# A change to a kernel

A Trainium2 kernel in Tile for eight cores. Each change is traced through the code before it is run; then its result is given, and at the end why.

## The inputs

From the reference program:

~~~python
kernel_name = 'mk_conv_attn_hybrid_d2_conv_nhwc768_r4_b21587'
~~~

The reference program's inputs, by name, type and shape, before any split over the cores:

~~~text
x: bfloat16 [16, 16, 16, 192]
L0_conv_W1: bfloat16 [48, 192]
L0_conv_b1: bfloat16 [48]
L0_conv_W2: bfloat16 [192, 48]
L0_conv_b2: bfloat16 [192]
L1_attn_Wq: bfloat16 [192, 192]
L1_attn_bq: bfloat16 [192]
L1_attn_Wk: bfloat16 [192, 16]
L1_attn_bk: bfloat16 [16]
L1_attn_Wv: bfloat16 [192, 16]
L1_attn_bv: bfloat16 [16]
L1_ffn_gate_w: bfloat16 [8, 192]
L1_ffn_gate_bank: bfloat16 [8, 192, 384]
L1_ffn_up_bank: bfloat16 [8, 192, 384]
L1_ffn_down_bank: bfloat16 [8, 384, 192]
~~~

## The kernel

This version passes the check below.

~~~python
import ml_dtypes
import numpy as np
import concourse.bass as bass
from concourse import mybir
from concourse.libnrt import PhysicalAddress, get_dma_mask_from_physical, logical_to_physical_core_id
F32 = mybir.dt.float32
BF16 = mybir.dt.bfloat16
F16 = mybir.dt.float16
ACT = mybir.ActivationFunctionType
ALU = mybir.AluOpType
AX = mybir.AxisListType
def input_shard_spec():
    return {"x": (("core_a", "core_b", "hbm"), None, None, None)}
def _lowpass():
    n, line = 16, 4
    k = np.arange(n)
    f = np.exp(-2j * np.pi * np.outer(k, k) / n)
    keep = np.zeros(n)
    keep[n // 2 - line:n // 2 + line] = 1.0
    keep = np.fft.ifftshift(keep)
    a = np.conj(f) @ np.diag(keep) @ f / n
    return np.real(np.kron(a, a))
def _consts():
    p = _lowpass()
    order = np.arange(256).reshape(128, 2)
    pt = np.zeros((128, 2, 2, 128), np.float32)
    for j in range(2):
        for jo in range(2):
            pt[:, j, jo, :] = p[np.ix_(order[:, jo], order[:, j])].T
    return np.eye(128, dtype=np.float32).astype(ml_dtypes.bfloat16), pt.reshape(128, 512).astype(np.float16)
def kernel(tc, ins, outs):
    nc = tc.nc
    out = outs[0][:, :, :, :]
    x = ins["x"][:, :, :, :].rearrange("i h w c -> i (h w) c")
    c1_np, c2_np = _consts()
    c1_d = nc.inline_tensor(c1_np, "c_first")
    c2_d = nc.inline_tensor(c2_np, "c_second")
    PE, DVE, ACTE = mybir.EngineType.PE, mybir.EngineType.DVE, mybir.EngineType.Activation
    with (
        tc.sbuf_pool(name="cst", bufs=1) as cst,
        tc.sbuf_pool(name="wrk", bufs=2) as wrk,
        tc.sbuf_pool(name="hid", bufs=4) as hid,
        tc.psum_pool(name="ps", bufs=8) as ps,
    ):
        xt = [cst.tile([128, 416], BF16, name=f"xt{i}") for i in range(2)]
        c1 = cst.tile([128, 128], BF16, name="c1")
        pm = cst.tile([128, 2, 256], F16, name="pm")
        w1g = cst.tile([128, 256], BF16, name="w1g")
        gwn = cst.tile([128, 256], BF16, name="gwn")
        b1r = cst.tile([128, 48], BF16, name="b1r")
        w1t = cst.tile([128, 2, 48], BF16, name="w1t")
        gwt = cst.tile([128, 2, 8], BF16, name="gwt")
        w2n = cst.tile([128, 2, 128], BF16, name="w2n")
        bvb = cst.tile([128, 16], BF16, name="bvb")
        ext = cst.tile([128, 3, 192], BF16, name="ext")
        wvx = cst.tile([128, 3, 16], BF16, name="wvx")
        wa = [cst.tile([128, 8, 384], BF16, name=f"w_{n}_a") for n in ("g", "u")]
        wt = cst.tile([128, 8, 384], BF16, name="w_tail")
        wd = cst.tile([128, 8, 3, 192], BF16, name="w_d")
        g = [cst.tile([128, 2, 128], BF16, name=f"g{i}") for i in range(2)]
        inv = [cst.tile([128, 256], BF16, name=f"inv{i}") for i in range(2)]
        xn = [cst.tile([128, 2, 256], F16, name=f"xn{i}") for i in range(2)]
        scr = cst.tile([128, 2], F32, name="scr")
        pos = cst.tile([128, 128], BF16, name="pos")
        neg = cst.tile([128, 128], BF16, name="neg")
        half = cst.tile([128, 2], F32, name="half")
        idh = cst.tile([128, 128], F16, name="idh")
        csn = cst.tile([128, 16], F32, name="csn")
        ident = c1[:]
        zed = cst.tile([128, 512], BF16, name="zed")
        with tc.manual_schedule(engines={PE, DVE, ACTE, mybir.EngineType.Pool, mybir.EngineType.SP}):
            nc.vector.memset(zed[:], 0.0)
            nc.vector.memset(wvx[:], 0.0)
            nc.vector.memset(w2n[:], 0.0)
            nc.vector.memset(b1r[:], 0.0)
            nc.vector.memset(w1g[:], 0.0)
            nc.vector.memset(scr[:], 0.0)
            nc.vector.memset(gwn[:], 0.0)
            nc.sync.dma_start(out=xt[0][:, 0:384], in_=x[0].rearrange("(p j) c -> p (j c)", j=2))
            nc.scalar.dma_start(out=c1[:], in_=c1_d[:, :])
            nc.sync.dma_start(out=w1g[0:48, 0:192], in_=ins["L0_conv_W1"][:, :])
            nc.scalar.dma_start(out=b1r[0:1, :], in_=ins["L0_conv_b1"][:].unsqueeze(0))
            nc.scalar.dma_start(out=pm[:], in_=c2_d[:, :].rearrange("p (j t) -> p j t", j=2))
            nc.scalar.activation(scr[:, 1:2], scr[:, 0:1], ACT.Gelu)
            nc.gpsimd.dma_start(out=wvx[0:96, 0:2, :], in_=ins["L1_attn_Wv"][:, :].rearrange("(k p) d -> p k d", k=2))
            nc.sync.dma_start(out=w2n[0:96, :, 0:48], in_=ins["L0_conv_W2"][:, :].rearrange("(k p) d -> p k d", k=2))
            nc.gpsimd.dma_start(out=w2n[0:96, :, 64:65], in_=ins["L0_conv_b2"][:].rearrange("(k p) -> p k", k=2).unsqueeze(2))
            nc.sync.dma_start(out=xt[1][:, 0:384], in_=x[1].rearrange("(p j) c -> p (j c)", j=2))
            nc.gpsimd.dma_start(out=gwn[0:8, 0:192], in_=ins["L1_ffn_gate_w"][:, :])
            nc.gpsimd.dma_start(out=bvb[:], in_=ins["L1_attn_bv"][:].partition_broadcast(128))
            gb, ub, db = (ins[f"L1_ffn_{n}_bank"][:, :, :] for n in ("gate", "up", "down"))
            for e0, e1 in ((0, 1), (1, 2), (2, 4), (4, 6), (6, 8)):
                for k, bank in enumerate((gb, ub)):
                    nc.sync.dma_start(out=wa[k][:, e0:e1, :], in_=bank[e0:e1, 0:128, :].rearrange("e c h -> c e h"))
                    nc.sync.dma_start(out=wt[64 * k:64 * k + 64, e0:e1, :], in_=bank[e0:e1, 128:192, :].rearrange("e c h -> c e h"))
                nc.sync.dma_start(out=wd[:, e0:e1], in_=db[e0:e1].rearrange("e (p b) c -> p e b c", b=3))
            nc.vector.memset(pos[:], 1.0)
            nc.vector.memset(w1t[:], 0.0)
            nc.vector.memset(ext[:, 0:2, :], 0.0)
            for i in range(2):
                nc.vector.memset(xt[i][:, 384:416], 0.0)
            nc.vector.memset(g[0][:], 0.0)
            nc.vector.memset(inv[0][:], 0.0)
            nc.vector.memset(inv[0][64:65, :], 1.0)
            nc.vector.memset(half[:], -0.5)
            nc.vector.memset(neg[:], -1.0)
            nc.gpsimd.memset(g[1][:], 0.0)
            nc.gpsimd.memset(inv[1][:], 0.0)
            nc.gpsimd.memset(inv[1][64:65, :], 1.0)
        def bank_(dt=F32, cols=512):
            return ps.tile([128, cols], dt, name="bk", tag="bk")
        def aux_(dt=F32, cols=512):
            return bank_(dt, cols)
        def warm(n, cols=512):
            pz = aux_()
            for _ in range(n):
                nc.tensor.matmul(pz[:, 0:cols], lhsT=zed[:, 0:128], rhs=zed[:, 0:cols], start=True, stop=True, skip_group_check=True)
        xtt = [cst.tile([128, 2, 256], BF16, name=f"xtt{i}") for i in range(2)]
        t1 = [cst.tile([128, 2, 192], F32, name=f"t1_{i}") for i in range(2)]
        xnt = [cst.tile([128, 2, 256], F16, name=f"xnt{i}") for i in range(2)]
        wgt = [cst.tile([128, 2, 8], F32, name=f"wgt{i}") for i in range(2)]
        def prep_a():
            pw = bank_(BF16, 1024)
            for k in range(2):
                nc.tensor.transpose(pw[:, k * 128:(k + 1) * 128], w1g[:, k * 96:k * 96 + 128], ident)
            nc.vector.tensor_copy(w1t[0:96, :, :], pw[0:96, 0:256].rearrange("p (k m) -> p k m", k=2)[:, :, 0:48])
        def prep_b():
            for k in range(2):
                nc.vector.tensor_copy(ext[0:96, k, k * 96:(k + 1) * 96], c1[0:96, 0:96])
            nc.vector.tensor_copy(idh[:], ident)
        def prep_c():
            pw = bank_(BF16, 1024)
            for k in range(2):
                nc.tensor.transpose(pw[:, k * 128:(k + 1) * 128], w2n[:, k, :], ident)
            nc.vector.tensor_copy(ext[:, 2, :].rearrange("p (k c) -> p k c", k=2), pw[:, 0:256].rearrange("p (k c) -> p k c", k=2)[:, :, 0:96])
            pr = bank_()
            for k in range(2):
                nc.tensor.matmul(pr[:, 0:16], lhsT=w2n[:, k, :], rhs=wvx[:, k, :], start=(k == 0), stop=(k == 1), skip_group_check=True)
            for k in range(2):
                nc.tensor.matmul(pr[:, 16:32], lhsT=neg[:], rhs=wvx[:, k, :], start=False, stop=(k == 1), skip_group_check=True)
            nc.vector.tensor_copy(wvx[:, 2, :], pr[:, 0:16])
            nc.vector.tensor_copy(csn[:], pr[:, 16:32])
        def prep_d():
            pw = aux_(BF16, 1024)
            for k in range(2):
                nc.tensor.transpose(pw[:, k * 128:(k + 1) * 128], gwn[:, k * 128:(k + 1) * 128], ident)
            nc.vector.tensor_copy(gwt[:], pw[:, 0:256].rearrange("p (k m) -> p k m", k=2)[:, :, 0:8])
        def front(i):
            for k in range(2):
                px = bank_(BF16, 1024)
                for j in range(2):
                    c0 = j * 192 + k * 96
                    nc.tensor.transpose(px[:, j * 128:(j + 1) * 128], xt[i][:, c0:c0 + 128], ident)
                if i == 0 and k == 0:
                    nc.vector.tensor_copy(xtt[i][:, k, :], px[:, 0:256])
                else:
                    nc.scalar.activation(xtt[i][:, k, :], px[:, 0:256], ACT.Copy)
            yield "xtt"
            pg = bank_()
            for j in range(2):
                for k in range(2):
                    nc.tensor.matmul(pg[:, j * 48:(j + 1) * 48], lhsT=xtt[i][:, k, j * 128:(j + 1) * 128], rhs=w1t[:, k, :], start=(j == 0 and k == 0), stop=False, skip_group_check=True)
                nc.tensor.matmul(pg[:, j * 48:(j + 1) * 48], lhsT=pos[:], rhs=b1r[:], start=False, stop=True, skip_group_check=True)
            nc.scalar.activation(g[i][:, :, 0:48], pg[:, 0:96].rearrange("p (j d) -> p j d", j=2), ACT.Gelu)
            yield "gelu"
            pt = ps.tile([128, 2, 208], F32, name="pt", tag="bk")
            for j in range(2):
                for k in range(2):
                    nc.tensor.matmul(pt[:, j, 0:192], lhsT=xtt[i][:, k, j * 128:(j + 1) * 128], rhs=ext[:, k, :], start=(j == 0 and k == 0), stop=False, skip_group_check=True)
            yield "tx"
            pv = bank_()
            for j in range(2):
                nc.tensor.matmul(pv[:, 0:256], lhsT=g[i][:, j, :], rhs=pm[:, j, :], start=(j == 0), stop=(j == 1))
            nc.scalar.activation(inv[i][0:48, :], pv[0:48, 0:256], ACT.Abs)
            yield "inv"
            for j in range(2):
                for k in range(2):
                    nc.tensor.matmul(pt[:, j, 192:208], lhsT=xtt[i][:, k, j * 128:(j + 1) * 128], rhs=wvx[:, k, :], start=False, stop=False, skip_group_check=True)
            for j in range(2):
                iv = inv[i][:, j * 128:(j + 1) * 128]
                nc.tensor.matmul(pt[:, j, 0:192], lhsT=iv, rhs=ext[:, 2, :], start=False, stop=True, skip_group_check=True)
                nc.tensor.matmul(pt[:, j, 192:208], lhsT=iv, rhs=wvx[:, 2, :], start=False, stop=True, skip_group_check=True)
            yield "t"
            mv = [wrk.tile([128, 2, 2], F32, name=f"mv{k}") for k in range(2)]
            rs = [wrk.tile([128, 2], F32, name=f"rs{k}") for k in range(2)]
            vc = wrk.tile([128, 2, 16], F32, name="vc")
            vs = wrk.tile([128, 2, 16], F32, name="vs")
            def stats(k, j, src, eps=True):
                st = wrk.tile([128, 6], F32, name=f"st{k}{j}")
                nc.vector.bn_stats(st[:], src)
                nc.vector.bn_aggr(mv[k][:, j, :], st[:])
                if eps:
                    nc.vector.tensor_scalar(rs[k][:, j:j + 1], mv[k][:, j, 1:2], 1e-5, None, op0=ALU.add)
                    nc.gpsimd.tensor_tensor(rs[k][:, j:j + 1], rs[k][:, j:j + 1], half[:, 0:1], op=ALU.pow)
            def heads(ap):
                return ap.rearrange("p (n d) -> p n d", d=16)
            def vsum(j):
                nc.vector.scalar_tensor_tensor(vs[:, j, :], in0=vc[:, j, :], scalar=rs[0][:, j:j + 1], in1=bvb[:], op0=ALU.mult, op1=ALU.add)
            def resid(j):
                nc.vector.tensor_add(heads(t1[i][:, j, :]), heads(pt[:, j, 0:192]), vs[:, j, :].unsqueeze(1).broadcast_to([128, 12, 16]))
            def norm(j):
                o = nc.vector.tensor_scalar(xn[i][:, j, 0:192], t1[i][:, j, :], mv[1][:, j, 0:1], rs[1][:, j:j + 1], op0=ALU.subtract, op1=ALU.mult)
                nc.vector.tensor_copy(xn[i][:, j, 192:256], xn[i][:, j, 128:192])
                return o
            if i == 0:
                for j in range(2):
                    stats(0, j, pt[:, j, 0:192])
                for j in range(2):
                    nc.vector.scalar_tensor_tensor(vc[:, j, :], in0=csn[:], scalar=mv[0][:, j, 0:1], in1=pt[:, j, 192:208], op0=ALU.mult, op1=ALU.add)
                yield "ln0"
                vsum(0)
                resid(0)
                st = [wrk.tile([128, 6], F32, name=f"sl{j}") for j in range(2)]
                nc.vector.bn_stats(st[0][:], t1[i][:, 0, :])
                vsum(1)
                nc.vector.bn_aggr(mv[1][:, 0, :], st[0][:])
                resid(1)
                nc.vector.tensor_scalar(rs[1][:, 0:1], mv[1][:, 0, 1:2], 1e-5, None, op0=ALU.add)
                nc.gpsimd.tensor_tensor(rs[1][:, 0:1], rs[1][:, 0:1], half[:, 0:1], op=ALU.pow)
                stats(1, 1, t1[i][:, 1, :])
                for j in range(2):
                    last = norm(j)
            else:
                ts = cst.tile([128, 2, 208], F32, name="ts")
                nc.scalar.activation(ts[:], pt[:], ACT.Copy)
                yield "ts"
                b2 = [128, 2, 16]
                for j in range(2):
                    stats(0, j, ts[:, j, 0:192], eps=False)
                nc.gpsimd.tensor_scalar(rs[0][:], mv[0][:, :, 1], 1e-5, None, op0=ALU.add)
                nc.gpsimd.tensor_tensor(rs[0][:], rs[0][:], half[:], op=ALU.pow)
                nc.gpsimd.tensor_mul(vc[:], csn[:].unsqueeze(1).broadcast_to(b2), mv[0][:, :, 0:1].broadcast_to(b2))
                nc.gpsimd.tensor_add(vc[:], vc[:], ts[:, :, 192:208])
                nc.gpsimd.tensor_mul(vs[:], vc[:], rs[0][:].unsqueeze(2).broadcast_to(b2))
                nc.gpsimd.tensor_add(vs[:], vs[:], bvb[:].unsqueeze(1).broadcast_to(b2))
                for j in range(2):
                    nc.gpsimd.tensor_add(heads(t1[i][:, j, :]), heads(ts[:, j, 0:192]), vs[:, j, :].unsqueeze(1).broadcast_to([128, 12, 16]))
                yield "ln1"
                for j in range(2):
                    stats(1, j, t1[i][:, j, :], eps=False)
                nc.gpsimd.tensor_scalar(rs[1][:], mv[1][:, :, 1], 1e-5, None, op0=ALU.add)
                nc.gpsimd.tensor_tensor(rs[1][:], rs[1][:], half[:], op=ALU.pow)
                yield "ln2"
                for j in range(2):
                    last = norm(j)
            px = [bank_(F16, 1024) if i == 0 else aux_(F16, 1024) for k in range(2)]
            yield last
            for j in range(2):
                for k in range(2):
                    nc.tensor.transpose(px[k][:, j * 128:(j + 1) * 128], xn[i][:, j, k * 128:(k + 1) * 128], idh[:])
                if i == 0 and j == 0:
                    warm(1)
            if i == 0:
                nc.vector.tensor_copy(xnt[i][:, 0, :], px[0][:, 0:256])
            else:
                nc.scalar.activation(xnt[i][:, 0, :], px[0][:, 0:256], ACT.Copy)
            nc.scalar.activation(xnt[i][:, 1, :], px[1][:, 0:256], ACT.Copy)
            yield "xn"
            pl = aux_()
            for j in range(2):
                for k in range(2):
                    nc.tensor.matmul(pl[:, j * 8:(j + 1) * 8], lhsT=xnt[i][:, k, j * 128:(j + 1) * 128], rhs=gwt[:, k, :], start=(j == 0 and k == 0), stop=(k == 1), skip_group_check=True)
            yield "logits"
            lg = wrk.tile([128, 2, 8], F32, name="lg")
            nc.vector.tensor_copy(lg[:], pl[:, 0:16].rearrange("p (j e) -> p j e", j=2))
            b8 = [128, 2, 8]
            mx = wrk.tile(b8, F32, name="mx")
            for j in range(2):
                nc.vector.max(mx[:, j, :], lg[:, j, :])
            d = wrk.tile(b8, F32, name="d")
            nc.vector.tensor_sub(d[:], mx[:, :, 0:1].broadcast_to(b8), lg[:])
            th = wrk.tile(b8, F32, name="th")
            nc.scalar.activation(th[:], d[:], ACT.Tanh, scale=0.5)
            me = wrk.tile(b8, F32, name="me")
            nc.vector.tensor_tensor(me[:], lg[:], mx[:, :, 1:2].broadcast_to(b8), op=ALU.is_ge)
            nc.vector.tensor_scalar(th[:], th[:], 1.0, None, op0=ALU.add)
            ee = wrk.tile(b8, F32, name="ee")
            nc.vector.reciprocal(ee[:], th[:])
            nc.vector.tensor_scalar(ee[:], ee[:], 2.0, -1.0, op0=ALU.mult, op1=ALU.add)
            s12 = wrk.tile([128, 2], F32, name="s12")
            zz = wrk.tile([128, 2], F32, name="zz")
            nc.vector.tensor_mul(me[:], me[:], ee[:])
            nc.vector.reduce_sum(zz[:], ee[:], axis=AX.X)
            nc.vector.reduce_sum(s12[:], me[:], axis=AX.X)
            nc.vector.scalar_tensor_tensor(s12[:], in0=zz[:], scalar=1e-8, in1=s12[:], op0=ALU.mult, op1=ALU.add)
            nc.vector.reciprocal(s12[:], s12[:])
            nc.vector.tensor_mul(wgt[i][:], me[:], s12[:].unsqueeze(2).broadcast_to(b8))
            yield "router"
        every = cst.tile([128, 8, 2, 2, 192], BF16, name="every")
        t2 = [cst.tile([128, 2, 192], BF16, name=f"t2_{i}") for i in range(2)]
        def gate_up(i, e0, **hooks):
            blocks = [(e0 + q, b) for q in range(2) for b in range(3)]
            pa = [bank_() for _ in range(6)]
            for n, (e, b) in enumerate(blocks):
                m, sl = n // 2, slice((n % 2) * 256, (n % 2) * 256 + 256)
                for k in range(2):
                    r = slice(64 * k, 64 * k + 64)
                    nc.tensor.matmul(pa[2 * m + k][:, sl], lhsT=wt[r, e, b::3], rhs=xnt[i][r, 1, :], start=(n % 2 == 0), stop=False, skip_group_check=True)
            hooks.get("tails", list)()
            hs = []
            for m in range(3):
                for k in range(2):
                    for n in (2 * m, 2 * m + 1):
                        e, b = blocks[n]
                        nc.tensor.matmul(pa[2 * m + k][:, (n % 2) * 256:(n % 2) * 256 + 256], lhsT=wa[k][:, e, b::3], rhs=xnt[i][:, 0, :], start=False, stop=True, skip_group_check=True)
                s = hid.tile([128, 512], BF16, name="s")
                nc.scalar.activation(s[:], pa[2 * m][:], ACT.Silu)
                h = hid.tile([128, 2, 256], BF16, name="h", bufs=7)
                nc.vector.tensor_mul(h[:].rearrange("p b t -> p (b t)"), pa[2 * m + 1][:], s[:])
                hs += [h[:, 0, :], h[:, 1, :]]
                hooks.get(f"m{m}", list)()
            return hs
        def down(i, e, hs):
            y = ps.tile([128, 2, 192], F32, name="y", tag="bk")
            for b in range(3):
                for j in range(2):
                    nc.tensor.matmul(y[:, j, :], lhsT=hs[b][:, j * 128:(j + 1) * 128], rhs=wd[:, e, b, :], start=(b == 0 and j == 0), stop=(b == 2), skip_group_check=True)
            if i == 1 and e % 2 == 0:
                for j in range(2):
                    nc.vector.scalar_tensor_tensor(t1[i][:, j, :], in0=y[:, j, :], scalar=wgt[i][:, j, e:e + 1], in1=t1[i][:, j, :], op0=ALU.mult, op1=ALU.add)
            else:
                yw = hid.tile([128, 2, 192], F32, name="yw")
                for j in range(2):
                    nc.scalar.activation(yw[:, j, :], y[:, j, :], ACT.Copy, scale=wgt[i][:, j, e:e + 1])
                dst = t2[i] if e == 7 else t1[i]
                (nc.gpsimd if i == 0 else nc.vector).tensor_add(dst[:], yw[:], t1[i][:])
        def down_last(i, e0, hs):
            for q in range(2):
                for j in range(2):
                    e = e0 + q
                    y = bank_()
                    for b in range(3):
                        nc.tensor.matmul(y[:, 0:192], lhsT=hs[3 * q + b][:, j * 128:(j + 1) * 128], rhs=wd[:, e, b, :], start=(b == 0), stop=(b == 2))
                    dst = t2[i] if q else t1[i]
                    nc.vector.scalar_tensor_tensor(dst[:, j, :], in0=y[:, 0:192], scalar=wgt[i][:, j, e:e + 1], in1=t1[i][:, j, :], op0=ALU.mult, op1=ALU.add)
        fr = [front(0), front(1)]
        def go(i, upto):
            for s in fr[i]:
                if s == upto or (upto == "xl" and not isinstance(s, str)):
                    return s
        with tc.manual_schedule(engines={PE, ACTE, DVE, mybir.EngineType.Pool}):
            warm(6)
            prep_b()
            go(0, "xtt")
            prep_a()
            warm(1)
            go(0, "gelu")
            go(0, "tx")
            go(0, "inv")
            prep_c()
            go(0, "t")
            prep_d()
            go(0, "ln0")
            go(1, "xtt")
            go(1, "gelu")
            nc.scalar.activation(scr[:, 1:2], g[1][:, 0, 0:1], ACT.Silu)
            go(1, "tx")
            go(1, "inv")
            warm(6)
            go(0, "xl")
            go(0, "xn")
            go(1, "t")
            go(1, "ts")
            go(1, "ln1")
            pairs = [(i, e) for i in range(2) for e in range(0, 8, 2)]
            prev = None
            for n, (i, e) in enumerate(pairs):
                if prev:
                    (pi, pe), ph = prev
                if n + 1 == len(pairs):
                    hs = gate_up(i, e, tails=lambda: down(pi, pe, ph[0:3]), m1=lambda: down(pi, pe + 1, ph[3:6]))
                    prev = (i, e), hs
                    break
                hs = gate_up(i, e, **({"tails": lambda: go(n // 4, "logits")} if n in (0, 4) else {}))
                if prev:
                    down(pi, pe, ph[0:3])
                    if n == 3:
                        go(1, "xn")
                    down(pi, pe + 1, ph[3:6])
                if n in (0, 4):
                    go(n // 4, "router")
                if n == 1:
                    go(1, "ln2")
                if n == 2:
                    go(1, "xl")
                prev = (i, e), hs
            down_last(*prev[0], prev[1])
        out_v = out.rearrange("(r i) h w c -> i r (h w) c", i=2).rearrange("i r (p j) c -> i p r j c", j=2)
        with tc.collective(replica_groups=[list(range(8))], shared_outs=[every[:]], sems=2) as cc:
            for i in range(2):
                for arm in tc.SwitchCoreId([mybir.EngineType.Pool], n=128):
                    rank = arm.logical % 8
                    root = logical_to_physical_core_id(arm.logical - rank)
                    mask = get_dma_mask_from_physical(arm.pa.phys, root)
                    pa = PhysicalAddress.from_phys(root)
                    if rank:
                        cc.remote_dma(every[:, rank, i].rearrange("p j c -> p (j c)"), t2[i][:].rearrange("p j c -> p (j c)"), remote_sem=cc.sems[i], dma_engine_mask=mask, pid=pa.pnc, routing_id=pa.rid)
                    else:
                        if i == 0:
                            cc.wait_entry_barrier(synchronizes=[every[:]])
                        total = 0
                        for r in range(1, 8):
                            total += bin(get_dma_mask_from_physical(logical_to_physical_core_id(arm.logical + r), root)).count("1")
                        cc.wait_inc(cc.sems[i], total, acquire=[every[:, 1:8, i]])
                for arm in tc.SwitchCoreId([mybir.EngineType.SP], n=128):
                    if arm.logical % 8 == 0:
                        nc.sync.dma_start(out=out_v[i, :, 0], in_=t2[i][:])
                        for r0, r1 in ((1, 5), (5, 8)):
                            nc.sync.dma_start(out=out_v[i, :, r0:r1], in_=every[:, r0:r1, i])
~~~

## The check

Each version is built for the chip and then run in the instruction-level simulator with its race detector on. The run must end, and the outputs must be finite and agree with the reference within bounds. A version can fail by a data race, a semaphore race, a deadlock, NaN or inf, wrong values, a read of memory that it has not written, or a refusal by the build. The simulator fills memory that was never written with NaN and refuses most reads of bytes that still belong to an earlier tile. Tile gives a tile its slot at its first write; tiles of one tag take their slots in the order in which the code first writes them, while other ready work may be reordered; a deadlock over slots is found when the kernel is built.

## Change 1, to the kernel above

~~~diff
--- before.py
+++ after.py
@@ -65,15 +65,16 @@
         neg = cst.tile([128, 128], BF16, name="neg")
         half = cst.tile([128, 2], F32, name="half")
         idh = cst.tile([128, 128], F16, name="idh")
+        eps = cst.tile([128, 1], F32, name="eps")
         csn = cst.tile([128, 16], F32, name="csn")
         ident = c1[:]
         zed = cst.tile([128, 512], BF16, name="zed")
         with tc.manual_schedule(engines={PE, DVE, ACTE, mybir.EngineType.Pool, mybir.EngineType.SP}):
+            nc.vector.memset(w1g[:], 0.0)
+            nc.vector.memset(b1r[:], 0.0)
+            nc.vector.memset(wvx[:], 0.0)
             nc.vector.memset(zed[:], 0.0)
-            nc.vector.memset(wvx[:], 0.0)
             nc.vector.memset(w2n[:], 0.0)
-            nc.vector.memset(b1r[:], 0.0)
-            nc.vector.memset(w1g[:], 0.0)
             nc.vector.memset(scr[:], 0.0)
             nc.vector.memset(gwn[:], 0.0)
             nc.sync.dma_start(out=xt[0][:, 0:384], in_=x[0].rearrange("(p j) c -> p (j c)", j=2))
@@ -104,6 +105,7 @@
             nc.vector.memset(inv[0][64:65, :], 1.0)
             nc.vector.memset(half[:], -0.5)
             nc.vector.memset(neg[:], -1.0)
+            nc.vector.memset(eps[:], 1e-5)
             nc.gpsimd.memset(g[1][:], 0.0)
             nc.gpsimd.memset(inv[1][:], 0.0)
             nc.gpsimd.memset(inv[1][64:65, :], 1.0)
@@ -161,25 +163,36 @@
                 for k in range(2):
                     nc.tensor.matmul(pg[:, j * 48:(j + 1) * 48], lhsT=xtt[i][:, k, j * 128:(j + 1) * 128], rhs=w1t[:, k, :], start=(j == 0 and k == 0), stop=False, skip_group_check=True)
                 nc.tensor.matmul(pg[:, j * 48:(j + 1) * 48], lhsT=pos[:], rhs=b1r[:], start=False, stop=True, skip_group_check=True)
+            if i == 0:
+                pt = [ps.tile([128, 208], F32, name="pt", tag="bk")[:] for _ in range(2)]
+            else:
+                both = ps.tile([128, 2, 208], F32, name="pt", tag="bk")
+                pt = [both[:, j, :] for j in range(2)]
+            def vraw():
+                for j in range(2):
+                    for k in range(2):
+                        nc.tensor.matmul(pt[j][:, 192:208], lhsT=xtt[i][:, k, j * 128:(j + 1) * 128], rhs=wvx[:, k, :], start=False, stop=False, skip_group_check=True)
+            for j in range(2):
+                for k in range(2):
+                    nc.tensor.matmul(pt[j][:, 0:192], lhsT=xtt[i][:, k, j * 128:(j + 1) * 128], rhs=ext[:, k, :], start=(k == 0 and (i == 0 or j == 0)), stop=False, skip_group_check=True)
+            if i == 1:
+                vraw()
+            yield "tx"
             nc.scalar.activation(g[i][:, :, 0:48], pg[:, 0:96].rearrange("p (j d) -> p j d", j=2), ACT.Gelu)
             yield "gelu"
-            pt = ps.tile([128, 2, 208], F32, name="pt", tag="bk")
-            for j in range(2):
-                for k in range(2):
-                    nc.tensor.matmul(pt[:, j, 0:192], lhsT=xtt[i][:, k, j * 128:(j + 1) * 128], rhs=ext[:, k, :], start=(j == 0 and k == 0), stop=False, skip_group_check=True)
-            yield "tx"
             pv = bank_()
             for j in range(2):
                 nc.tensor.matmul(pv[:, 0:256], lhsT=g[i][:, j, :], rhs=pm[:, j, :], start=(j == 0), stop=(j == 1))
+            yield "inv_mm"
             nc.scalar.activation(inv[i][0:48, :], pv[0:48, 0:256], ACT.Abs)
             yield "inv"
-            for j in range(2):
-                for k in range(2):
-                    nc.tensor.matmul(pt[:, j, 192:208], lhsT=xtt[i][:, k, j * 128:(j + 1) * 128], rhs=wvx[:, k, :], start=False, stop=False, skip_group_check=True)
+            if i == 0:
+                vraw()
+            yield "tv"
             for j in range(2):
                 iv = inv[i][:, j * 128:(j + 1) * 128]
-                nc.tensor.matmul(pt[:, j, 0:192], lhsT=iv, rhs=ext[:, 2, :], start=False, stop=True, skip_group_check=True)
-                nc.tensor.matmul(pt[:, j, 192:208], lhsT=iv, rhs=wvx[:, 2, :], start=False, stop=True, skip_group_check=True)
+                nc.tensor.matmul(pt[j][:, 0:192], lhsT=iv, rhs=ext[:, 2, :], start=False, stop=True, skip_group_check=True)
+                nc.tensor.matmul(pt[j][:, 192:208], lhsT=iv, rhs=wvx[:, 2, :], start=False, stop=True, skip_group_check=True)
             yield "t"
             mv = [wrk.tile([128, 2, 2], F32, name=f"mv{k}") for k in range(2)]
             rs = [wrk.tile([128, 2], F32, name=f"rs{k}") for k in range(2)]
@@ -197,32 +210,38 @@
             def vsum(j):
                 nc.vector.scalar_tensor_tensor(vs[:, j, :], in0=vc[:, j, :], scalar=rs[0][:, j:j + 1], in1=bvb[:], op0=ALU.mult, op1=ALU.add)
             def resid(j):
-                nc.vector.tensor_add(heads(t1[i][:, j, :]), heads(pt[:, j, 0:192]), vs[:, j, :].unsqueeze(1).broadcast_to([128, 12, 16]))
+                nc.vector.tensor_add(heads(t1[i][:, j, :]), heads(pt[j][:, 0:192]), vs[:, j, :].unsqueeze(1).broadcast_to([128, 12, 16]))
             def norm(j):
                 o = nc.vector.tensor_scalar(xn[i][:, j, 0:192], t1[i][:, j, :], mv[1][:, j, 0:1], rs[1][:, j:j + 1], op0=ALU.subtract, op1=ALU.mult)
                 nc.vector.tensor_copy(xn[i][:, j, 192:256], xn[i][:, j, 128:192])
                 return o
+            def rstd(k):
+                nc.scalar.activation(rs[k][:], mv[k][:, :, 1], ACT.Sqrt, bias=eps[:])
+            def stats2(k, src):
+                st = [wrk.tile([128, 6], F32, name=f"st{k}{j}") for j in range(2)]
+                for j in range(2):
+                    nc.vector.bn_stats(st[j][:], src(j))
+                for j in range(2):
+                    nc.vector.bn_aggr(mv[k][:, j, :], st[j][:])
             if i == 0:
-                for j in range(2):
-                    stats(0, j, pt[:, j, 0:192])
-                for j in range(2):
-                    nc.vector.scalar_tensor_tensor(vc[:, j, :], in0=csn[:], scalar=mv[0][:, j, 0:1], in1=pt[:, j, 192:208], op0=ALU.mult, op1=ALU.add)
-                yield "ln0"
-                vsum(0)
-                resid(0)
-                st = [wrk.tile([128, 6], F32, name=f"sl{j}") for j in range(2)]
-                nc.vector.bn_stats(st[0][:], t1[i][:, 0, :])
-                vsum(1)
-                nc.vector.bn_aggr(mv[1][:, 0, :], st[0][:])
-                resid(1)
-                nc.vector.tensor_scalar(rs[1][:, 0:1], mv[1][:, 0, 1:2], 1e-5, None, op0=ALU.add)
-                nc.gpsimd.tensor_tensor(rs[1][:, 0:1], rs[1][:, 0:1], half[:, 0:1], op=ALU.pow)
-                stats(1, 1, t1[i][:, 1, :])
-                for j in range(2):
-                    last = norm(j)
+                stats2(0, lambda j: pt[j][:, 0:192])
+                rstd(0)
+                for j in range(2):
+                    nc.vector.scalar_tensor_tensor(vc[:, j, :], in0=csn[:], scalar=mv[0][:, j, 0:1], in1=pt[j][:, 192:208], op0=ALU.mult, op1=ALU.add)
+                nc.vector.reciprocal(rs[0][:], rs[0][:])
+                for j in range(2):
+                    vsum(j)
+                for j in range(2):
+                    resid(j)
+                stats2(1, lambda j: t1[i][:, j, :])
+                rstd(1)
+                nc.vector.reciprocal(rs[1][:], rs[1][:])
+                for j in range(2):
+                    last = nc.vector.tensor_scalar(xn[i][:, j, 0:192], t1[i][:, j, :], mv[1][:, j, 0:1], rs[1][:, j:j + 1], op0=ALU.subtract, op1=ALU.mult)
+                nc.vector.tensor_copy(xn[i][:, :, 192:256], xn[i][:, :, 128:192])
             else:
                 ts = cst.tile([128, 2, 208], F32, name="ts")
-                nc.scalar.activation(ts[:], pt[:], ACT.Copy)
+                nc.scalar.activation(ts[:], both[:], ACT.Copy)
                 yield "ts"
                 b2 = [128, 2, 16]
                 for j in range(2):
@@ -245,16 +264,14 @@
                     last = norm(j)
             px = [bank_(F16, 1024) if i == 0 else aux_(F16, 1024) for k in range(2)]
             yield last
-            for j in range(2):
-                for k in range(2):
+            for k in range(2) if i == 0 else (1, 0):
+                for j in range(2):
                     nc.tensor.transpose(px[k][:, j * 128:(j + 1) * 128], xn[i][:, j, k * 128:(k + 1) * 128], idh[:])
-                if i == 0 and j == 0:
-                    warm(1)
-            if i == 0:
-                nc.vector.tensor_copy(xnt[i][:, 0, :], px[0][:, 0:256])
-            else:
-                nc.scalar.activation(xnt[i][:, 0, :], px[0][:, 0:256], ACT.Copy)
-            nc.scalar.activation(xnt[i][:, 1, :], px[1][:, 0:256], ACT.Copy)
+            for k in (1, 0):
+                if i == 0:
+                    nc.vector.tensor_copy(xnt[i][:, k, :], px[k][:, 0:256])
+                else:
+                    nc.scalar.activation(xnt[i][:, k, :], px[k][:, 0:256], ACT.Copy)
             yield "xn"
             pl = aux_()
             for j in range(2):
@@ -310,12 +327,12 @@
                 hs += [h[:, 0, :], h[:, 1, :]]
                 hooks.get(f"m{m}", list)()
             return hs
-        def down(i, e, hs):
+        def down(i, e, hs, dve=False):
             y = ps.tile([128, 2, 192], F32, name="y", tag="bk")
             for b in range(3):
                 for j in range(2):
                     nc.tensor.matmul(y[:, j, :], lhsT=hs[b][:, j * 128:(j + 1) * 128], rhs=wd[:, e, b, :], start=(b == 0 and j == 0), stop=(b == 2), skip_group_check=True)
-            if i == 1 and e % 2 == 0:
+            if dve or i == 1 and e % 2 == 0:
                 for j in range(2):
                     nc.vector.scalar_tensor_tensor(t1[i][:, j, :], in0=y[:, j, :], scalar=wgt[i][:, j, e:e + 1], in1=t1[i][:, j, :], op0=ALU.mult, op1=ALU.add)
             else:
@@ -339,39 +356,42 @@
                 if s == upto or (upto == "xl" and not isinstance(s, str)):
                     return s
         with tc.manual_schedule(engines={PE, ACTE, DVE, mybir.EngineType.Pool}):
-            warm(6)
+            warm(5)
             prep_b()
             go(0, "xtt")
             prep_a()
             warm(1)
             go(0, "gelu")
-            go(0, "tx")
             go(0, "inv")
+            nc.scalar.activation(scr[:, 1:2], inv[0][:, 0:1], ACT.Sqrt)
             prep_c()
+            go(0, "tv")
             go(0, "t")
             prep_d()
-            go(0, "ln0")
             go(1, "xtt")
+            go(1, "tx")
+            warm(9)
+            go(0, "xl")
             go(1, "gelu")
             nc.scalar.activation(scr[:, 1:2], g[1][:, 0, 0:1], ACT.Silu)
-            go(1, "tx")
-            go(1, "inv")
-            warm(6)
-            go(0, "xl")
             go(0, "xn")
-            go(1, "t")
-            go(1, "ts")
-            go(1, "ln1")
             pairs = [(i, e) for i in range(2) for e in range(0, 8, 2)]
             prev = None
             for n, (i, e) in enumerate(pairs):
                 if prev:
                     (pi, pe), ph = prev
                 if n + 1 == len(pairs):
-                    hs = gate_up(i, e, tails=lambda: down(pi, pe, ph[0:3]), m1=lambda: down(pi, pe + 1, ph[3:6]))
+                    def pre():
+                        down(pi, pe, ph[0:3], dve=True)
+                        down(pi, pe + 1, ph[3:6], dve=True)
+                    hs = gate_up(i, e, tails=pre)
                     prev = (i, e), hs
                     break
                 hs = gate_up(i, e, **({"tails": lambda: go(n // 4, "logits")} if n in (0, 4) else {}))
+                if n == 0:
+                    go(1, "inv")
+                    go(1, "t")
+                    go(1, "ts")
                 if prev:
                     down(pi, pe, ph[0:3])
                     if n == 3:
@@ -379,6 +399,8 @@
                     down(pi, pe + 1, ph[3:6])
                 if n in (0, 4):
                     go(n // 4, "router")
+                if n == 0:
+                    go(1, "ln1")
                 if n == 1:
                     go(1, "ln2")
                 if n == 2:
~~~

### Trace

1. Hunks in order.
 - New `eps` [128,1] F32; first-section memsets reordered; `eps` memset to 1e-5.
 - `front`: for i=0 `pt` becomes two one-bank tiles, for i=1 one tile `both`, all tag `bk`. `vraw` writes columns 192:208. `tx` moves before the Gelu; yields `inv_mm` and `tv` are added.
 - For i=0, LN goes through `rstd` (ScalarE Sqrt) plus a VectorE reciprocal; `ln0` disappears.
 - Transpose and copy order of `px` changes; `warm(1)` is dropped.
 - `down` gains `dve`; the driver is reordered. Front 1's `inv`, `t`, `ts`, `ln1` move behind the first `gate_up`, and the last iteration issues both `down` calls in `tails`.

2. New names. `nc.vector.memset(eps[:], 1e-5)` stands in the first section, before `bias=eps[:]`. `stats(k, j, src, eps=True)` has a parameter of the same name, but `rstd` is a separate function and sees the tile. `both` exists only for i=1, and only the `else` branch reads it. Moved memsets of `w1g`, `b1r`, `wvx` still precede their DMAs in code, and `zed` still precedes `warm(5)`. Names are all bound.

3. Do the generators stop where the driver asks? Front 0 yields xtt, tx, gelu, inv_mm, inv, tv, t, last, xn, logits, router. The driver asks xtt, gelu (passing tx), inv, tv, t, xl, xn, then logits and router at n=0. Front 1 is asked xtt, tx, gelu, then inv, t, ts, ln1 at n=0, ln2 at n=1, xl at n=2, xn at n=3, logits and router at n=4. Each request lies ahead of the generator's position, so none exhausts it.

4. PSUM accumulation, i=0. Each `pt[j]` has its own bank, with `start=(k == 0 and (i == 0 or j == 0))` true at k=0 for both j. That clears the bank's bits. Columns 0:192 are overwritten at k=0 and added at k=1. Later `vraw`, with `start=False`, meets clear bits in 192:208, overwrites at k=0 and adds at k=1. The `iv` matmuls add on both ranges.
 For i=1, only j=0,k=0 starts; j=1,k=0 falls on clear bits in columns 208:400 and overwrites. `both` takes 2*208*4 = 1664 bytes, inside 2048. The Trainium skill's page on PSUM gives exactly this idiom: one `first_mm` per bank, then disjoint columns. No later start hits these banks while the tiles live. The sums are unchanged.

5. Sources of these matmuls. `ext[:, k, :]` comes from its memset and `prep_b`, before `go(0, "xtt")`. `ext[:, 2, :]`, `wvx[:, 2, :]` and `csn` come from `prep_c`, called before `go(0, "tv")` and `go(0, "t")`. `vraw` of front 1 runs after `prep_c` too and reads only wvx k=0,1. Writers precede readers.

6. Is the Sqrt path legal and finite? `nc.scalar.activation(rs[k][:], mv[k][:, :, 1], ACT.Sqrt, bias=eps[:])` has a [128,2] input and output, with a per-partition fp32 bias. Variance is nonnegative plus 1e-5; the root is positive and its reciprocal finite. The result is the same quantity as the earlier power of -0.5. The ScalarE page notes that Sqrt's table is loose (65536 ULP budget) but measures 58 ULP, far below bf16 rounding here. The warm-up Sqrt reads `inv[0][:, 0:1]`: rows 0:48 are Abs results, row 64 is one, other rows zero. Nothing negative reaches it.

7. i=0 chain. `stats2(0)` fills mv, `rstd(0)` writes rs[0], VectorE computes vc, inverts rs[0], then vsum, resid, stats2(1), rstd(1), reciprocal, xn. One operand of the vc operation and one of resid lies in PSUM, so the single-PSUM-input rule holds. The merged copy fills `xn[i][:, :, 192:256]` for both j before the transposes read it. Both xnt halves are copied. Cross-engine steps are tile accesses, which Tile orders.

8. Slots up to the first `gate_up`. After `go(1, "tx")` the tiles possibly alive are pt 2, pg1, both, then pz from `warm(9)`: 5 of 8, plus finished tiles awaiting release. Does front 1's delayed Gelu block anything? ScalarE order is xtt copies, rstd(0), rstd(1), Gelu of pg1, Silu. rstd waits only on VectorE, whose inputs come from PE work already issued. pg1 is ready earlier. No cycle arises.

9. `gate_up` n=0. `both` stays alive until `ts`, which now comes after it. The pa tiles take 6, both 1, and `pl` from the `tails` hook 1: exactly 8. Earlier px, pz, pg1 and pt tiles are freed by operations issued before. PE can thus write all six pa and pl.
 Next `go(1, "inv")` writes `pv`, a ninth tile. It waits for a pa bank, freed by Silu of m=0 or its `tensor_mul`, neither needing pv. ScalarE then does Abs, PE the `iv` matmuls, ScalarE the `ts` copy, which frees both. pl is freed by VectorE's `lg` copy after the three multiplies. The chain moves.
 If slots rotated strictly, would pa4, eight tiles after both, wait for `ts` behind it? The slots are allocated from a free pool, so a released bank of another tile serves instead.

10. n=1 to n=6. At n=1 both and pl are freed by instructions already issued, leaving six pa plus y tiles. At n=3 the sequence is pa 6, y, px 2, y; the eighth and later wait on pa readers, which depend on earlier PE work. With (1, 0) order px[1] is written first, matching its first copy.

11. Last iteration. `pre` writes two y tiles while six pa live: 6+2 = 8. VectorE consumes y of e=4 and 5 before m=0's multiply; their PE producers precede m=0's matmuls. h tiles: three from n=6 plus three new, under 7. `dve=True` for e=5 updates `t1[1]` in place, as e=4 does; neither e is 7, so `t2[1]` remains for `down_last`, and `t2[0]` still comes from `down(0, 7)`.

12. The riskiest access is `both` held across the first `gate_up`, at exactly eight banks; the `tensor_mul` and Silu that release pa, ahead of `pv`, close it. Remaining uncertainty lies in slot allocation, which would show as a deadlock. No race, bad value or illegal operand follows from the lines, so the version is expected to pass.

Verdict before the run: it passes the check (chance of passing: 85 in 100).

### Result

The version passed the check.

## Why change 1 passed

A near version deadlocked:

~~~text
concourse.bass_interp.DeadlockException: Deadlock detected!
Tile bk_370 (needed by I-371, InstMatmult from kernel.py::276) is waiting for a slot of tag 'bk' (without tag= or offset=, a tile's tag is its name) of pool 'ps' (bufs=8); all of that tag's slots are held by bk_352, bk_353, bk_354, bk_355, bk_356, bk_357, pt_291, pt_292.
If the tiles on a line above must be live at the same time, raise bufs= for their tag or give some of them another tag.
Core 0, ins I-372, InstMatmult from kernel.py::276 deadlocked waiting for instruction I-371, InstMatmult from kernel.py::276 to start in instruction I-372
[cut]
~~~

From that version to this one:

~~~diff
--- before.py
+++ after.py
@@ -164,5 +164,9 @@
                     nc.tensor.matmul(pg[:, j * 48:(j + 1) * 48], lhsT=xtt[i][:, k, j * 128:(j + 1) * 128], rhs=w1t[:, k, :], start=(j == 0 and k == 0), stop=False, skip_group_check=True)
                 nc.tensor.matmul(pg[:, j * 48:(j + 1) * 48], lhsT=pos[:], rhs=b1r[:], start=False, stop=True, skip_group_check=True)
-            pt = [ps.tile([128, 208], F32, name="pt", tag="bk") for _ in range(2)]
+            if i == 0:
+                pt = [ps.tile([128, 208], F32, name="pt", tag="bk")[:] for _ in range(2)]
+            else:
+                both = ps.tile([128, 2, 208], F32, name="pt", tag="bk")
+                pt = [both[:, j, :] for j in range(2)]
             def vraw():
                 for j in range(2):
@@ -171,5 +175,5 @@
             for j in range(2):
                 for k in range(2):
-                    nc.tensor.matmul(pt[j][:, 0:192], lhsT=xtt[i][:, k, j * 128:(j + 1) * 128], rhs=ext[:, k, :], start=(k == 0), stop=False, skip_group_check=True)
+                    nc.tensor.matmul(pt[j][:, 0:192], lhsT=xtt[i][:, k, j * 128:(j + 1) * 128], rhs=ext[:, k, :], start=(k == 0 and (i == 0 or j == 0)), stop=False, skip_group_check=True)
             if i == 1:
                 vraw()
@@ -238,6 +242,5 @@
             else:
                 ts = cst.tile([128, 2, 208], F32, name="ts")
-                for j in range(2):
-                    nc.scalar.activation(ts[:, j, :], pt[j][:], ACT.Copy)
+                nc.scalar.activation(ts[:], both[:], ACT.Copy)
                 yield "ts"
                 b2 = [128, 2, 16]
@@ -373,7 +376,4 @@
             nc.scalar.activation(scr[:, 1:2], g[1][:, 0, 0:1], ACT.Silu)
             go(0, "xn")
-            def early():
-                go(0, "logits")
-                go(1, "inv_mm")
             pairs = [(i, e) for i in range(2) for e in range(0, 8, 2)]
             prev = None
@@ -388,5 +388,5 @@
                     prev = (i, e), hs
                     break
-                hs = gate_up(i, e, **({"tails": early} if n == 0 else {"tails": lambda: go(1, "logits")} if n == 4 else {}))
+                hs = gate_up(i, e, **({"tails": lambda: go(n // 4, "logits")} if n in (0, 4) else {}))
                 if n == 0:
                     go(1, "inv")
~~~

The tightest place is the first `gate_up`. By the `tails` hook PE has written six `pa` banks, front 1's residual sums are still live, and `pl` needs a bank. Here those sums sit in one tile, `both = ps.tile([128, 2, 208], F32, name="pt", tag="bk")`: 6 + 1 + 1 = 8 of `bufs=8`.

The near version gave each j a tile. Its message lists six held `bk` tiles (352 to 357, the `pa` banks) plus pt_291 and pt_292, so bk_370 finds no slot. That tile is `pl`: by the diff headers, line 276 of the near version is the matmul that writes `pl`, and the twelve opening `pa` matmuls fill the numbers 358 to 369. The closing `pa` matmuls stand behind it on PE, and `pt` is freed only by the `ts` copy, after front 1's later `iv` matmuls: a cycle.

Its `early` hook also asked `go(1, "inv_mm")` inside `tails`. With the merged tile alone, `pv` would have been a ninth tile ahead of the closing matmuls (not run). Now `go(1, "inv")` follows `gate_up`, whose Silu and `tensor_mul` release `pa` banks.

Sharing a bank stays correct through `start=(k == 0 and (i == 0 or j == 0))`: only the first matmul clears the bits, the idiom of the Trainium skill's PSUM page. The slot limit comes from the code and the message.

On a chip. No chip run of this version is shown, and a pass in the simulator leaves that open.

The trace in hindsight. The forecast was right. Step 9 decided it: six `pa`, `both` and `pl` make exactly eight, and `pv` comes after `gate_up`, when `pa` banks are released.

Step 10 is false in "the eighth and later wait on pa readers": six `pa` and one `y` make seven, so the first `px` can take the eighth slot; the first that must wait for a `pa` reader is the ninth. The chain still closes.

The passing build settles step 12's doubt about slot allocation and step 9's question whether strict rotation blocks `pa`. Step 9's free-pool answer agrees with the stated allocator.

To carry over. When work is moved across a stage that fills most of a PSUM tag, count the slots held at each first write, including tiles left open by the delayed work, and check that whatever frees a slot is not queued on PE behind the write that waits.
